# A change to a kernel

A Trainium2 kernel in raw Bass. Each change is traced through the code before it is run; then its result is given, and at the end why.

## The inputs

From the reference program:

~~~python
kernel_name = 'mk_flamingo_gated_d1_seqx_r4_e969a6'
~~~

The reference program's inputs, by name, type and shape:

~~~text
x: float32 [4, 512, 256]
ctx_1024: float32 [4, 512, 256]
g_xattn: float32 [1]
g_ffn: float32 [1]
L0_xattn_igate_w: float32 [8, 768]
L0_xattn_igate_b: float32 [8]
L0_xattn_fgate_w: float32 [8, 768]
L0_xattn_fgate_b: float32 [8]
L0_xattn_ln_scale: float32 [256]
L0_ffn_gate_w: float32 [8, 256]
L0_ffn_lb_bias: float32 [8]
L0_ffn_w1: float32 [8, 256, 256]
L0_ffn_w2: float32 [8, 256, 256]
L0_ffn_cfc: float32 [256, 256]
L0_ffn_cproj: float32 [256, 256]
~~~

## The kernel

This version passes the check below. Parts that the changes do not touch are left out, as marked.

~~~python
from contextlib import ExitStack
import numpy as np
# ... lines 3 to 8 stand in the diff
AX = mybir.AxisListType
P = 128
B, S, D = 4, 512, 256
NH, DH = 8, 32
C = S // P
KC = D // P
NBH = B * NH
HG = NH // 4
DV = DH + 1
GV = 4 * DV
E = 8
NE = E + 1
# ... lines 21 to 31 stand in the diff
            return es.enter_context(nc.sbuf_tensor(name, shape, dt))
        def sem(name):
            return es.enter_context(nc.semaphore(name))
        x_all = sb("x_all", [P, B, C, D])
# ... lines 36 to 42 stand in the diff
        w_stage = sb("w_stage", [P, 3, 2, KC, D])
        xT = qT2[:].rearrange("p t b k s -> p (t b k s)").bitcast(F32).rearrange("p (b k s) -> p b k s", b=B, k=KC)
# ... lines 45 to 50 stand in the diff
        pick3 = sb("pick3", [96, NBH], BF16)
        is_head = sb("is_head", [NBH, 4])
        head_rows = sb("head_rows", [NBH, P])
        is_group = sb("is_group", [NBH, B * HG])
# ... lines 55 to 58 left out
        before = sb("before", [P, E, E])
        consts = sb("consts", [P, D + E + 2])
        tanhs = sb("tanhs", [P, 2])
# ... lines 62 to 67 left out
        route = sb("route", [P, KC, E])
# ... lines 69 to 87 left out
        rs2 = sb("rs2", [P, 2, C])
        nb2 = sb("nb2", [P, 2, C])
        minus1 = sb("minus1", [P, C])
        k_wt = sb("k_wt", [P, C - 1, D])
        d_sb = sb("d_sb", [P, 2, S])
        p_sb = sb("p_sb", [P, PS, S])
# ... lines 94 to 98 left out
        h_n = sb("h_n", [P, C, D])
        zeros_c = h_n[:, 0].bitcast(BF16)
        lo_rows = p_sb[0:NBH, 0:2]
        relu_z = q_tok[:, :, :, :].rearrange("p a c d -> p a (c d)").rearrange("p a (h s) -> p a h s", h=KC)
        values = vaug[:].rearrange("p b c h d -> p (b c h d)")
# ... lines 104 to 117 stand in the diff
        l_ctx = [sem(f"l_ctx{b}") for b in range(B)]
        l_w = [sem(f"l_w{i}") for i in range(3)]
        l_gate, l_bias, l_consts, l_route = sem("l_gate"), sem("l_bias"), sem("l_consts"), sem("l_route")
        stored = sem("stored")
        g_step = sem("g_step")
        ident_ok, const_ok, ones_ok = sem("ident_ok"), sem("const_ok"), sem("ones_ok")
        before_ok = sem("before_ok")
        tanh_ok, gain_ok = sem("tanh_ok"), sem("gain_ok")
        pad_ok = sem("pad_ok")
        v_step = sem("v_step")
# ... lines 128 to 141 left out
        k_wt_ok, d_ok, exp_ok, qk_ok, p_ok, pv_ok = (
            sem(n) for n in ("k_wt_ok", "d_ok", "exp_ok", "qk_ok", "p_ok", "pv_ok"))
        local_ok, masked_ok, carry_ok, state_ok, inter_ok, scaled_ok, comb_ok = (
            sem(n) for n in ("local_ok", "masked_ok", "carry_ok", "state_ok", "inter_ok", "scaled_ok", "comb_ok"))
        n0_ok, n1_ok, n2_ok, n3_ok, hn_ok, stA_ok, mvA_ok, varA_ok, rsA_ok, hl_ok, gained_ok, x1_ok = (
            sem(n) for n in ("n0_ok", "n1_ok", "n2_ok", "n3_ok", "hn_ok", "stA_ok", "mvA_ok", "varA_ok", "rsA_ok", "hl_ok", "gained_ok", "x1_ok"))
# ... lines 148 to 158 stand in the diff
            def load_x(b):
                sp.dma_start(x_all[:, b], x[b].rearrange("(c p) d -> p c d", p=P)).then_inc(l_x[b], 16)
            def load_kT(b):
                sp.dma_start(kT_stage[:, b], ctxT[b].rearrange("(k p) s -> p k s", p=P)).then_inc(l_kT[b], 16)
# ... lines 163 to 196 left out
            with sp.Fori(2, B) as b:
                next_group(b, 0)
                for i in range(3):
                    if i == 2:
# ... lines 201 to 208 stand in the diff
        def _(gp):
            g = nc.gpsimd
            g.memset(ident[:], 0.0).then_inc(g_step, 1)
            gp.wait_ge(g_step, 1)
            g.affine_select(out=ident[:], in_=ident[:], compare_op=ALU.not_equal, fill=1.0, base=0,
                            pattern=[[-1, P]], channel_multiplier=1).then_inc(ident_ok, 1)
# ... lines 215 to 293 left out
            def add_residual(t):
                for half in range(2):
# ... lines 296 to 298 left out
                    g.tensor_tensor(h_n[:, at], h_n[:, at], ln_gain[:].unsqueeze(1).to_broadcast([P, 2, D]),
                                    ALU.mult).then_inc(gained_ok, 1)
                    gp.wait_ge(gained_ok, n)
                    g.tensor_tensor(x_all[:, t, at].rearrange("p c d -> p (c d)"),
                                    x_all[:, t, at].rearrange("p c d -> p (c d)"),
# ... lines 304 to 310 stand in the diff
                e = 3 * (b - 1) + i
                gp.wait_ge(w_hi_ok, e + 1)
                g.tensor_tensor(w_lo[:, e].rearrange("p a k d -> p (a k d)"),
                                w_stage[:, i].rearrange("p a k d -> p (a k d)"),
                                w_hi[:, e].rearrange("p a k d -> p (a k d)"), ALU.subtract).then_inc(w_ok, 1)
            gp.wait_ge(ex_ok, 1)
            gp.wait_ge(l_ctx[0], 16 * C)
            weigh_keys(0)
            g.memset(before[:], 1.0).then_inc(g_step, 1)
# ... lines 320 to 325 stand in the diff
            gp.wait_ge(mid_ok, 1)
            gp.wait_ge(l_ctx[1], 16 * C)
            weigh_keys(1)
            for b in range(1, B):
# ... lines 330 to 334 left out
                if b + 1 < B:
                    gp.wait_ge(l_ctx[b + 1], 16 * C)
# ... lines 337 to 364 stand in the diff
            def transpose_q(b):
                if b >= 2:
                    pe.wait_ge(q_lo_ok, KC * (b - 1))
                pe.wait_ge(q_ok, b + 1)
                for k in range(KC):
                    for c in range(C):
                        last = nc.tensor.transpose(bank[2 + 2 * (b % 2) + k][:, c * P:(c + 1) * P],
# ... lines 372 to 480 left out
            with pe.Fori(1, B) as b:
                batch(b, False)
            def transpose_x(b):
                lo = 2 * (b % 2)
                pe.wait_ge(xn_ok, b + 1)
# ... lines 486 to 565 stand in the diff
            act.wait_ge(l_consts, 16)
            s.activation(tanhs[:], consts[:, D + E:D + E + 2], ACT.Tanh).then_inc(tanh_ok, 1)
            s.preload_act_table_set("natural_log_exp_and_others")
            def normalise(to, data, rs, nb, done, chunks=range(C)):
                for c in chunks:
                    last = s.activation(to[:, c, :], data[:, c, :], ACT.Identity, bias=nb[:, c:c + 1], scale=rs[:, c:c + 1])
                if done is not None:
                    last.then_inc(done, 1)
# ... lines 574 to 625 left out
            def state_high(b, hg):
# ... lines 627 to 630 left out
                s.activation(state2[:, 0, hg], state[:, hg], ACT.Copy).then_inc(state_hi_ok, 1)
            def normaliseA(t, half):
                if half == 0:
                    act.wait_ge(rsA_ok, t + 1)
                normalise(h_n[:], h_n[:], rs2[:, 0], nb2[:, 0], hl_ok, (2 * half, 2 * half + 1))
# ... lines 636 to 642 stand in the diff
                    if j % 4 == 1:
                        state_high(b, j // 4)
                    if before and j in (0, 2, 4):
# ... lines 646 to 651 stand in the diff
            batch(1, 1)
            with act.Fori(2, B) as b:
                batch(b, 2)
            def copy_x(b):
                lo = 2 * (b % 2)
                for k in range(KC):
# ... lines 658 to 701 stand in the diff
            steps = [0]
            def step(ins):
                steps[0] += 1
                ins.then_inc(v_step, 1)
                dve.wait_ge(v_step, steps[0])
# ... lines 707 to 806 left out
            def group_combine(b, hg):
                n = b * HG + hg
                dve.wait_ge(inter_ok, n + 1)
                v.tensor_tensor(carried[:].rearrange("p c (h d) -> p c h d", h=4),
                                bank[6][:, 0:(C - 1) * GV].rearrange("p (c h d) -> p c h d", c=C - 1, h=4),
                                ex[:, 1:C, bass.ds(NBH + n * 4, 4)].unsqueeze(3).to_broadcast([P, C - 1, 4, DV]),
                                ALU.mult).then_inc(scaled_ok, 1)
                dve.wait_ge(pv_ok, (n + 1) * 4)
                h4 = h_sum[:, :, hg * 4:hg * 4 + 4, :].rearrange("p c h d -> p c (h d)")
                v.tensor_copy(h4[:, 0], bank[4][:, 0:GV])
                dve.wait_ge(scaled_ok, n + 1)
                v.tensor_tensor(h4[:, 1], bank[4][:, GV:2 * GV], carried[:, 0], ALU.add)
                v.tensor_tensor(h4[:, 2:4], bank[5][:, 0:2 * GV].rearrange("p (c g) -> p c g", c=2),
                                carried[:, 1:3], ALU.add).then_inc(comb_ok, 1)
# ... lines 821 to 895 left out
            with dve.Fori(2, B) as b:
                batch(b, 2)
            def low_x(b):
                lo = 2 * (b % 2)
                for k in range(KC):
# ... lines 901 to 947 stand in the diff
                    at = slice(2 * half, 2 * half + 2)
                    dve.wait_ge(hl_ok, 2 * t + half + 1)
                    step(v.tensor_tensor(h_n[:, at], h_n[:, at], ln_gain[:].unsqueeze(1).to_broadcast([P, 2, D]), ALU.mult))
# ... lines 951 to 1000 stand in the diff
    from concourse.bass_utils import run_bass_kernel_spmd
# ... lines 1002 to 1004 left out
    up = np.concatenate([halves(a(L0_ffn_cfc)[None]), halves(a(L0_ffn_w1))], 1)
    down = np.concatenate([halves(a(L0_ffn_cproj)[None]), halves(a(L0_ffn_w2))], 1)
    gates = np.concatenate([a(L0_xattn_igate_w), a(L0_xattn_fgate_w)], 0)
    arrays = {
# ... lines 1009 to 1013 left out
        "gate_b": np.stack([np.tile(a(L0_xattn_igate_b), B), np.tile(a(L0_xattn_fgate_b), B)], 1),
        "row": np.concatenate([a(L0_xattn_ln_scale), a(L0_ffn_lb_bias), a(g_xattn), a(g_ffn)])[None],
        "route_w": a(L0_ffn_gate_w).T.reshape(KC, P, E).transpose(1, 0, 2),
    }
    arrays = {n: np.ascontiguousarray(v) for n, v in arrays.items()}
# ... lines 1019 to 1024 stand in the diff
~~~

## The check

Each version is built for the chip and then run in the instruction-level simulator with its race detector on. The run must end, and the outputs must be finite and agree with the reference within bounds. A version can fail by a data race, a semaphore race, a deadlock, NaN or inf, wrong values, a read of memory that it has not written, or a refusal by the build. The simulator fills memory that was never written with NaN and refuses most reads of bytes that still belong to an earlier tile.

## Change 1, to the kernel above

~~~diff
--- before.py
+++ after.py
@@ -3,6 +3,8 @@
 import concourse.bass as bass
 from concourse import mybir
 F32 = mybir.dt.float32
+I32 = mybir.dt.int32
+U32 = mybir.dt.uint32
 BF16 = mybir.dt.bfloat16
 ALU = mybir.AluOpType
 ACT = mybir.ActivationFunctionType
@@ -21,11 +23,20 @@
 PS = 4
 LAG = 2
 MIXED = 3
+T = B * S
+UNIT = 256
+HALF = UNIT // P
+BLOCKS = T // UNIT + 1
+REGION = BLOCKS * UNIT
+NU = (2 * T + E * (UNIT - 1)) // UNIT
+ROW = D + 2
+XB, YB = 4, 3
+NOWHERE = 1 << 20
 LN_EPS, EPS, W_EPS = 1e-5, 1e-6, 1e-6
 SCALE = float(DH) ** -0.5
 NEG = -1e30
 LOWEST = -3.0e38
-def gated_block(nc, x, ctx, ctxT, experts, gate_w, gate_b, row, route_w, out):
+def gated_block(nc, x, ctx, ctxT, experts, gate_w, gate_b, row, route_w, xs, ys, out):
     es = ExitStack()
     with es:
         def sb(name, shape, dt=F32):
@@ -36,7 +47,7 @@
         qT2 = sb("qT2", [P, 2, B, KC, S], BF16)
         kT2 = sb("kT2", [P, 2, B, KC, S], BF16)
         q_pad = sb("q_pad", [P, 2, NH, S], BF16)
-        xn = sb("xn", [P, B, C, D])
+        img01 = sb("img01", [P, 2, C, 2, ROW])
         vaug = sb("vaug", [P, B, C, NH, DV])
         w_hi = sb("w_hi", [P, NE, 2, KC, D], BF16)
         w_lo = sb("w_lo", [P, NE, 2, KC, D], BF16)
@@ -45,6 +56,12 @@
         xT_hi, xT_lo = kT2[:, 0], kT2[:, 1]
         kT_stage = w_hi[:].rearrange("p e a k d -> p (e a k d)").bitcast(F32)[:, 0:B * KC * S]\
             .rearrange("p (b k s) -> p b k s", b=B, k=KC)
+        img2 = q_pad[:].rearrange("p t h s -> p (t h s)").bitcast(F32)[:, 0:C * 2 * ROW]\
+            .rearrange("p (c k d) -> p c k d", c=C, k=2)
+        img3 = w_stage[:].rearrange("p i a k d -> p (i a k d)")[:, 0:C * 2 * ROW]\
+            .rearrange("p (c k d) -> p c k d", c=C, k=2)
+        def img(b):
+            return img01[:, b] if not isinstance(b, int) or b < 2 else (img2, img3)[b - 2]
         ident = sb("ident", [P, P])
         ident_b = sb("ident_b", [P, P], BF16)
         mask = sb("mask", [P, C, P], BF16)
@@ -104,14 +121,49 @@
         sq = values[:, 0:KC * S].rearrange("p (h s) -> p h s", h=KC)
         sq_hi, sq_lo = (values[:, i * KC * S:(i + 1) * KC * S].bitcast(BF16)
                         .rearrange("p (t h s) -> p t h s", t=2, h=KC) for i in (1, 2))
-        logits = sb("logits", [P, B * C, E])
-        biased = sb("biased", [P, B * C, E])
-        lead, tied = (t[:, 0:2].rearrange("p a s -> p (a s)").rearrange("p (t n) -> p t n", t=B * C)
-                          for t in (d_sb, p_sb))
-        rank = sb("rank", [P, B * C, E])
-        probs = sb("probs", [P, B * C, E])
-        total = sb("total", [P, B * C])
-        weight = sb("weight", [P, B * C, NE])
+        unit_z, unit_sq = relu_z[:, :, 0], sq
+        unit_hi, unit_lo = (t[:, :, 0].rearrange("p u (h s) -> p u h s", h=KC) for t in (sq_hi, sq_lo))
+        y_sb = p_sb[:].rearrange("p a s -> p (a s)")[:, 0:YB * HALF * D].rearrange("p (u j d) -> p u j d", u=YB, j=HALF)
+        x_in = img01[:].rearrange("p b c k d -> p (b c k d)")[:, 0:XB * HALF * ROW].rearrange("p (u j d) -> p u j d", u=XB, j=HALF)
+        xu = q_pad[:].rearrange("p t h s -> p (t h s)")[:, 2 * C * 2 * ROW:][:, 0:4 * KC * UNIT]\
+            .rearrange("p (u t k s) -> p u t k s", u=2, t=2, k=KC)
+        y_tok = [t[:].rearrange("p t b k s -> p (t b k s)").bitcast(F32)
+                 .rearrange("p (b c k d) -> p b c k d", b=2, c=C, k=2) for t in (qT2, kT2)]
+        ltri = sb("ltri", [P, P], BF16)
+        ones_b = sb("ones_b", [P, P], BF16)
+        fill = sb("fill", [P, ROW])
+        logits = sb("logits", [P, B, C, E])
+        probs = sb("probs", [P, B, C, E])
+        biased = sb("biased", [P, C, E])
+        lead, tied = (t[:, 0:1].rearrange("p a s -> p (a s)")[:, at:at + C * E * E].rearrange("p (t n) -> p t n", t=C)
+                      for t, at in ((d_sb, 0), (d_sb, C * E * E)))
+        rank = sb("rank", [P, C, E])
+        chosen = sb("chosen", [P, C, E], BF16)
+        onehot = sb("onehot", [P, 2, C, E])
+        picked = sb("picked", [P, 2, C, E])
+        prob_k = sb("prob_k", [P, 2, C])
+        total = sb("total", [P, C])
+        pos = sb("pos", [P, C, E])
+        slot = sb("slot", [P, B, 2, C], I32)
+        base = sb("base", [P, E])
+        first_row = sb("first_row", [P, E])
+        first_row_i = sb("first_row_i", [P, E], I32)
+        multiples = sb("multiples", [P, E])
+        multiples_i = sb("multiples_i", [P, E], I32)
+        unit_no = sb("unit_no", [P, NU])
+        unit_no_i = sb("unit_no_i", [P, NU], I32)
+        count = sb("count", [1, E])
+        over = sb("over", [1, E, E])
+        n_units = sb("n_units", [1, E])
+        zeros8 = sb("zeros8", [1, E])
+        unit_end = sb("unit_end", [1, E])
+        jump = sb("jump", [1, E])
+        passed = d_sb[0:1, 1, 0:NU * E].rearrange("p (u e) -> p u e", u=NU)
+        n_passed = sb("n_passed", [1, NU])
+        block_of = sb("block_of", [1, NU])
+        tail_tab = sb("tail_tab", [1, E], I32)
+        block_tab = sb("block_tab", [1, 24], I32)
+        expert_tab = sb("expert_tab", [1, 24], I32)
         bank = [es.enter_context(nc.psum_tensor(f"bank{i}", [P, 512], F32)) for i in range(8)]
         l_x = [sem(f"l_x{b}") for b in range(B)]
         l_kT = [sem(f"l_kT{b}") for b in range(B)]
@@ -148,11 +200,19 @@
         stB_ok, mvB_ok, varB_ok, rsB_ok, xn_ok = (sem(n) for n in ("stB_ok", "mvB_ok", "varB_ok", "rsB_ok", "xn_ok"))
         w_hi_ok, w_ok = sem("w_hi_ok"), sem("w_ok")
         xT_psum, xT_hi_ok, xT_f_ok, xT_lo_ok = sem("xT_psum"), sem("xT_hi_ok"), sem("xT_f_ok"), sem("xT_lo_ok")
-        biased_ok, lead_ok = sem("biased_ok"), sem("lead_ok")
-        logit_psum, logit_ok, sel_exp_ok = (
-            sem(n) for n in ("logit_psum", "logit_ok", "sel_exp_ok"))
+        logit_psum, logit_ok, sel_exp_ok = (sem(n) for n in ("logit_psum", "logit_ok", "sel_exp_ok"))
+        chosen_ok, pos_psum, pos_free, slot_ok = (sem(n) for n in ("chosen_ok", "pos_psum", "pos_free", "slot_ok"))
+        route_const, fill_ok, row_ok, table_ok = (sem(n) for n in ("route_const", "fill_ok", "row_ok", "table_ok"))
         up_ok, relu_ok, hi_ok, sq_ok, lo_ok, down_ok, acc_ok = (
             sem(n) for n in ("up_ok", "relu_ok", "hi_ok", "sq_ok", "lo_ok", "down_ok", "acc_ok"))
+        sent, filled = sem("sent"), sem("filled")
+        l_unit = [sem(f"l_unit{i}") for i in range(XB)]
+        u_x, u_hi, u_lo, u_up, u_relu, u_sq_hi, u_sq, u_sq_lo, u_down = (
+            sem(n) for n in ("u_x", "u_hi", "u_lo", "u_up", "u_relu", "u_sq_hi", "u_sq", "u_sq_lo", "u_down"))
+        u_ya, u_yb = sem("u_ya"), sem("u_yb")
+        returned = [sem(f"returned{i}") for i in range(YB)]
+        l_y = [sem(f"l_y{b}") for b in range(B)]
+        y_first, y_ok = sem("y_first"), sem("y_ok")
         block = es.enter_context(nc.Block())
         @block.sync
         def _(sp):
@@ -201,8 +261,31 @@
                         next_group(b, 1)
                     sp.wait_ge(w_ok, 3 * (b - 2) + i + 2)
                     load_expert(b, i)
+            sp.wait_ge(fill_ok, 1)
+            sp.dma_start(xs[E * REGION:].rearrange("(j p) d -> p j d", p=P),
+                         fill[:].unsqueeze(1).to_broadcast([P, HALF, ROW])).then_inc(filled, 16)
+            sp.wait_ge(table_ok, 1)
+            tails = [sp.value_load(tail_tab[0:1, e:e + 1], min_val=e * REGION, max_val=e * REGION + T) for e in range(E)]
+            for e in range(E):
+                sp.dma_start(xs[bass.ds(tails[e], UNIT)].rearrange("(j p) d -> p j d", p=P),
+                             fill[:].unsqueeze(1).to_broadcast([P, HALF, ROW])).then_inc(filled, 16)
+            sp.wait_ge(table_ok, 2)
+            sp.wait_ge(filled, 16 * (E + 1))
+            sp.wait_ge(sent, 16 * 2 * C * B)
+            for u in range(NU):
+                at = sp.value_load(block_tab[0:1, u:u + 1], min_val=0, max_val=E * BLOCKS)
+                if u >= XB:
+                    sp.wait_ge(returned[(u - XB) % YB], 16 * HALF * ((u - XB) // YB + 1))
+                sp.dma_start(x_in[:, u % XB], xs[bass.ds(at * UNIT, UNIT)].rearrange("(j p) d -> p j d", p=P))\
+                    .then_inc(l_unit[u % XB], 16)
+            sp.wait_ge(acc_ok, B)
+            for i in range(YB):
+                sp.wait_ge(returned[i], 16 * HALF * len(range(i, NU, YB)))
             for b in range(B):
-                sp.wait_ge(acc_ok, (NE - 1) * B + b + 1)
+                sp.dma_start(y_tok[b // 2][:, b % 2], ys[b * S * 2:(b + 1) * S * 2].rearrange("(c p k) d -> p c k d", p=P, k=2))\
+                    .then_inc(l_y[b], 16)
+            for b in range(B):
+                sp.wait_ge(y_ok, b + 1)
                 sp.dma_start(out[b].rearrange("(c p) d -> p c d", p=P), x_all[:, b]).then_inc(stored, 16)
             sp.wait_ge(stored, 16 * B)
         @block.gpsimd
@@ -304,7 +387,7 @@
                                     h_n[:, at].rearrange("p c d -> p (c d)"), ALU.add).then_inc(x1_ok, 1)
             def expert_norm(t):
                 if t > 0:
-                    gp.wait_ge(xn_ok, t)
+                    gp.wait_ge(row_ok, t)
                 gp.wait_ge(mvB_ok, t + 1)
                 rsqrt(mv2[:, 1], rs2[:, 1], nb2[:, 1], varB_ok, negB_ok, t + 1, rsB_ok)
             def low_part(b, i):
@@ -320,6 +403,22 @@
             gp.wait_ge(g_step, 14)
             g.affine_select(out=before[:], in_=before[:], compare_op=ALU.is_gt, fill=0.0, base=0,
                             pattern=[[1, E], [-1, E]], channel_multiplier=0).then_inc(before_ok, 1)
+            g.memset(ones_b[:], 1.0).then_inc(g_step, 1)
+            g.memset(fill[:, 0:D], 0.0)
+            g.memset(fill[:, D + 1:], 0.0)
+            g.memset(fill[:, D:D + 1].bitcast(I32), NOWHERE).then_inc(fill_ok, 1)
+            gp.wait_ge(g_step, 15)
+            g.affine_select(out=ltri[:], in_=ones_b[:], compare_op=ALU.is_gt, fill=0.0, base=0,
+                            pattern=[[1, P]], channel_multiplier=-1).then_inc(route_const, 1)
+            g.iota(first_row_i[:], [[REGION, E]], base=0, channel_multiplier=0)
+            g.iota(multiples_i[:], [[UNIT, E]], base=0, channel_multiplier=0)
+            g.iota(unit_no_i[:], [[1, NU]], base=0, channel_multiplier=0).then_inc(g_step, 1)
+            gp.wait_ge(g_step, 16)
+            g.tensor_copy(first_row[:], first_row_i[:])
+            g.tensor_copy(base[:], first_row_i[:])
+            g.tensor_copy(multiples[:], multiples_i[:])
+            g.tensor_copy(unit_no[:], unit_no_i[:])
+            g.memset(zeros8[:], 0.0).then_inc(route_const, 1)
             g.memset(total[:], 0.0).then_inc(w_ok, 1)
             gp.wait_ge(gain_ok, 1)
             gp.wait_ge(am3_ok, 1)
@@ -337,28 +436,37 @@
                     weigh_keys(b + 1)
                 add_residual(b - 1)
                 low_part(b, 2)
-            def low_x(b):
-                gp.wait_ge(xT_f_ok, KC * (b + 1))
-                g.tensor_tensor(xT_lo[:, b].rearrange("p k s -> p (k s)"), xT[:, b].rearrange("p k s -> p (k s)"),
-                                xT_hi[:, b].rearrange("p k s -> p (k s)"), ALU.subtract).then_inc(xT_lo_ok, KC)
-            gp.wait_ge(xT_lo_ok, KC)
-            low_x(1)
+            def name_rows(b):
+                words = img(b)[:, :, :, D].bitcast(I32)
+                if b == 2:
+                    gp.wait_ge(qk_ok, B * NH)
+                g.iota(words, [[2 * P, C], [1, 2]], base=2 * b * S, channel_multiplier=2).then_inc(g_step, 1)
+            def send(b, k, c):
+                g.indirect_dma_start(
+                    out=xs, out_offset=bass.IndirectOffsetOnAxis(ap=slot[:, b, k, c:c + 1].bitcast(U32), axis=0),
+                    in_=img(b)[:, c, k, :], in_offset=None, bounds_check=E * REGION - 1, oob_is_err=False).then_inc(sent, 16)
             expert_norm(B - 2)
+            for b in range(B):
+                name_rows(b)
+            gp.wait_ge(g_step, 16 + B)
             attention_norm(B - 1)
-            low_x(2)
-            expert_norm(B - 1)
-            def compare(n, at):
-                count = len(range(C * B)[at])
-                gp.wait_ge(logit_ok, n + 1)
-                g.tensor_tensor(biased[:, at], logits[:, at],
-                                consts[:, D:D + E].unsqueeze(1).to_broadcast([P, count, E]), ALU.add).then_inc(biased_ok, 1)
-                gp.wait_ge(biased_ok, n + 1)
-                g.tensor_tensor(lead[:, at].rearrange("p t (j i) -> p t j i", j=E),
-                                biased[:, at].unsqueeze(2).to_broadcast([P, count, E, E]),
-                                biased[:, at].unsqueeze(3).to_broadcast([P, count, E, E]), ALU.subtract).then_inc(lead_ok, 1)
-            compare(0, slice(0, 3 * C))
-            low_x(B - 1)
-            compare(1, slice(3 * C, B * C))
+            for b in range(B):
+                gp.wait_ge(slot_ok, b + 1)
+                gp.wait_ge(row_ok, b + 1)
+                for k in range(2):
+                    for c in range(C):
+                        send(b, k, c)
+                    if b == 0 and k == 0:
+                        expert_norm(B - 1)
+            for u in range(NU):
+                gp.wait_ge(l_unit[u % XB], 16 * (u // XB + 1))
+                gp.wait_ge(u_ya, u + 1)
+                gp.wait_ge(u_yb, u + 1)
+                for j in range(HALF):
+                    g.indirect_dma_start(
+                        out=ys, out_offset=bass.IndirectOffsetOnAxis(ap=x_in[:, u % XB, j, D:D + 1].bitcast(U32), axis=0),
+                        in_=y_sb[:, u % YB, j, :], in_offset=None, bounds_check=2 * T - 1, oob_is_err=False)\
+                        .then_inc(returned[u % YB], 16)
         @block.tensor
         def _(pe):
             mm = nc.tensor.matmul
@@ -486,80 +594,140 @@
                 for k in range(KC):
                     for c in range(C):
                         last = nc.tensor.transpose(bank[lo + k][:, c * P:(c + 1) * P],
-                                                   xn[:, b, c, k * P:(k + 1) * P], ident[:])
+                                                   img(b)[:, c, 0, k * P:(k + 1) * P], ident[:])
                     last.then_inc(xT_psum, 1)
-            def router(b, to, at):
+            def router(b):
                 pe.wait_ge(xT_f_ok, KC * (b + 1))
+                if b >= 2:
+                    pe.wait_ge(pos_free, b - 1)
                 for c in range(C):
                     for k in range(KC):
-                        last = mm(to[:, at + c * E:at + (c + 1) * E], xT[:, b, k, c * P:(c + 1) * P], route[:, k, :],
+                        last = mm(bank[7 - b % 2][:, c * E:(c + 1) * E], xT[:, b, k, c * P:(c + 1) * P], route[:, k, :],
                                   start=(k == 0), stop=(k == KC - 1))
                 last.then_inc(logit_psum, 1)
-            def up(e, b):
-                n = e * B + b
+            def places(b):
+                to = bank[7 - b % 2]
+                pe.wait_ge(chosen_ok, b + 1)
+                pe.wait_ge(logit_ok, b + 1)
+                flat = chosen[:].rearrange("p c e -> p (c e)")
+                mm(to[:, 64:64 + C * E], ltri[:], flat, start=True, stop=False)
+                for c in range(C - 1):
+                    n = C - 1 - c
+                    mm(to[:, 64 + (c + 1) * E:64 + C * E].rearrange("p (c e) -> p c e", c=n), ones_b[:],
+                       chosen[:, c:c + 1, :].to_broadcast([P, n, E]), start=False, stop=(c == C - 2))
+                for c in range(C):
+                    last = mm(to[:, 128:128 + E], ones_b[:], chosen[:, c, :], start=(c == 0), stop=(c == C - 1))
+                last.then_inc(pos_psum, 1)
+            def up(b):
                 if b == 0:
-                    pe.wait_ge(w_ok, e + 2)
-                if not isinstance(n, int) or n >= 2:
-                    pe.wait_ge(relu_ok, KC * (n - 1))
+                    pe.wait_ge(w_ok, 2)
+                if b >= 2:
+                    pe.wait_ge(relu_ok, KC * (b - 1))
                 for h in range(KC):
                     for k in range(KC):
                         for m, (w, xx) in enumerate(((w_hi, xT_hi), (w_hi, xT_lo), (w_lo, xT_hi))):
-                            last = mm(bank[2 * (b % 2) + h][:], w[:, e, 0, k, h * P:(h + 1) * P], xx[:, b, k, :],
+                            last = mm(bank[2 * (b % 2) + h][:], w[:, 0, 0, k, h * P:(h + 1) * P], xx[:, b, k, :],
                                       start=(k == 0 and m == 0), stop=(k == KC - 1 and m == MIXED - 1))
                     last.then_inc(up_ok, 1)
-            def down(e, b):
-                n = e * B + b
-                pe.wait_ge(hi_ok, KC * (n + 1))
-                pe.wait_ge(lo_ok, KC * (n + 1))
-                if not isinstance(n, int) or n >= 2:
-                    pe.wait_ge(acc_ok, n - 1)
+            def down(b):
+                pe.wait_ge(hi_ok, KC * (b + 1))
+                pe.wait_ge(lo_ok, KC * (b + 1))
+                if b >= 1:
+                    pe.wait_ge(acc_ok, b)
                 for c in range(C):
                     for h in range(KC):
                         for m, (s, w) in enumerate(((sq_hi, w_hi), (sq_hi, w_lo), (sq_lo, w_hi))):
                             at = (c % 2) * D
-                            last = mm(bank[4 + 2 * (b % 2) + c // 2][:, at:at + D],
-                                      s[:, b % 2, h, c * P:(c + 1) * P], w[:, e, 1, h, :],
+                            last = mm(bank[4 + c // 2][:, at:at + D],
+                                      s[:, b % 2, h, c * P:(c + 1) * P], w[:, 0, 1, h, :],
                                       start=(h == 0 and m == 0), stop=(h == KC - 1 and m == MIXED - 1))
                 last.then_inc(down_ok, 1)
             def split_x(b):
                 pe.wait_ge(xT_hi_ok, KC * (b + 1))
                 pe.wait_ge(xT_lo_ok, KC * (b + 1))
+            def unit_transpose(u):
+                pe.wait_ge(l_unit[u % XB], 16 * (u // XB + 1))
+                if u >= 2:
+                    pe.wait_ge(u_lo, u - 1)
+                    pe.wait_ge(u_hi, u - 1)
+                for k in range(KC):
+                    for j in range(HALF):
+                        last = nc.tensor.transpose(bank[u % 2][:, (k * HALF + j) * P:(k * HALF + j + 1) * P],
+                                                   x_in[:, u % XB, j, k * P:(k + 1) * P], ident[:])
+                last.then_inc(u_x, 1)
+            def unit_up(u, e):
+                pe.wait_ge(u_hi, u + 1)
+                pe.wait_ge(u_lo, u + 1)
+                if u >= 2:
+                    pe.wait_ge(u_relu, u - 1)
+                for h in range(KC):
+                    for k in range(KC):
+                        for m, (w, part) in enumerate(((w_hi, 0), (w_hi, 1), (w_lo, 0))):
+                            last = mm(bank[2 + u % 2][:, h * UNIT:(h + 1) * UNIT], w[:, e, 0, k, h * P:(h + 1) * P],
+                                      xu[:, u % 2, part, k, :],
+                                      start=(k == 0 and m == 0), stop=(k == KC - 1 and m == MIXED - 1))
+                last.then_inc(u_up, 1)
+            def unit_down(u, e):
+                pe.wait_ge(u_sq_hi, u + 1)
+                pe.wait_ge(u_sq_lo, u + 1)
+                if u >= 2:
+                    pe.wait_ge(u_ya, u - 1)
+                    pe.wait_ge(u_yb, u - 1)
+                for j in range(HALF):
+                    for h in range(KC):
+                        for m, (s, w) in enumerate(((unit_hi, w_hi), (unit_hi, w_lo), (unit_lo, w_hi))):
+                            last = mm(bank[4 + 2 * j + u % 2][:, 0:D],
+                                      s[:, u % 2, h, j * P:(j + 1) * P], w[:, e, 1, h, :],
+                                      start=(h == 0 and m == 0), stop=(h == KC - 1 and m == MIXED - 1))
+                last.then_inc(u_down, 1)
             pe.wait_ge(exp_ok, B * NH)
             transpose_x(0)
             head_values(B - 1, NH - 2)
             head_values(B - 1, NH - 1)
             pe.wait_ge(p_ok, B * NH)
             transpose_x(1)
+            pe.wait_ge(l_route, 16)
+            pe.wait_ge(route_const, 2)
+            pe.wait_ge(comb_ok, HG * B)
+            router(0)
             split_x(0)
-            up(0, 0)
+            up(0)
+            router(1)
+            places(0)
             split_x(1)
-            up(0, 1)
-            pe.wait_ge(comb_ok, HG * B)
+            up(1)
             pe.wait_ge(relu_ok, KC)
             transpose_x(2)
-            down(0, 0)
-            down(0, 1)
-            pe.wait_ge(l_route, 16)
+            places(1)
+            down(0)
+            router(2)
+            down(1)
+            places(2)
+            pe.wait_ge(relu_ok, 2 * KC)
+            transpose_x(3)
             split_x(2)
-            up(0, 2)
-            pe.wait_ge(acc_ok, 1)
-            for b in range(3):
-                router(b, bank[4], b * C * E)
-            transpose_x(3)
-            pe.wait_ge(logit_ok, 1)
-            down(0, 2)
-            pe.wait_ge(acc_ok, 2)
-            router(3, bank[6], 0)
+            up(2)
+            router(3)
             split_x(3)
-            up(0, 3)
-            pe.wait_ge(logit_ok, 2)
-            with pe.Fori(1, NE) as e:
-                up(e, 0)
-                down(e - 1, B - 1)
-                for b in range(1, B):
-                    up(e, b)
-                    down(e, b - 1)
-            down(NE - 1, B - 1)
+            up(3)
+            places(3)
+            down(2)
+            down(3)
+            pe.wait_ge(w_ok, NE + 1)
+            pe.wait_ge(relu_ok, B * KC)
+            pe.wait_ge(acc_ok, B)
+            pe.wait_ge(table_ok, 2)
+            of = [pe.value_load(expert_tab[0:1, u:u + 1], min_val=1, max_val=E) for u in range(2)]
+            unit_transpose(0)
+            unit_transpose(1)
+            unit_up(0, of[0])
+            for u in range(NU):
+                if u + 2 < NU:
+                    of.append(pe.value_load(expert_tab[0:1, u + 2:u + 3], min_val=1, max_val=E))
+                    unit_transpose(u + 2)
+                if u + 1 < NU:
+                    unit_up(u + 1, of[u + 1])
+                unit_down(u, of[u])
         @block.scalar
         def _(act):
             s = nc.scalar
@@ -636,7 +804,9 @@
             def normaliseB(t, half):
                 if half == 0:
                     act.wait_ge(rsB_ok, t + 1)
-                normalise(xn[:, t], x_all[:, t], rs2[:, 1], nb2[:, 1], xn_ok if half else None, (2 * half, 2 * half + 1))
+                normalise(img(t)[:, :, 0, 0:D], x_all[:, t], rs2[:, 1], nb2[:, 1], xn_ok if half else None, (2 * half, 2 * half + 1))
+            def second_rows(t, half):
+                normalise(img(t)[:, :, 1, 0:D], x_all[:, t], rs2[:, 1], nb2[:, 1], row_ok if half else None, (2 * half, 2 * half + 1))
             def batch(b, before):
                 for j in range(NH):
                     head_exp(b, j)
@@ -646,6 +816,7 @@
                         high_part(b, j // 2)
                     if before > 1 and j in (3, 7):
                         normaliseB(b - 2, j // 4)
+                        second_rows(b - 2, j // 4)
                     if before and j in (5, 6):
                         normaliseA(b - 1, j - 5)
             batch(0, 0)
@@ -658,44 +829,76 @@
                     act.wait_ge(xT_psum, KC * b + k + 1)
                     s.activation(xT_hi[:, b, k, :], bank[lo + k][:], ACT.Copy).then_inc(xT_hi_ok, 1)
                     s.activation(xT[:, b, k, :], bank[lo + k][:], ACT.Copy).then_inc(xT_f_ok, 1)
-            def relu(e, b):
-                n = e * B + b
+            def relu(b):
                 for h in range(KC):
-                    act.wait_ge(up_ok, KC * n + h + 1)
-                    if not isinstance(n, int) or n >= 2:
-                        act.wait_ge(sq_ok, KC * (n - 2) + h + 1)
+                    act.wait_ge(up_ok, KC * b + h + 1)
+                    if b >= 2:
+                        act.wait_ge(sq_ok, KC * (b - 2) + h + 1)
                     s.activation(relu_z[:, b % 2, h, :], bank[2 * (b % 2) + h][:], ACT.Relu).then_inc(relu_ok, 1)
                 for h in range(KC):
-                    act.wait_ge(relu_ok, KC * n + h + 1)
-                    if not isinstance(n, int) or n >= 2:
-                        act.wait_ge(down_ok, n - 1)
+                    act.wait_ge(relu_ok, KC * b + h + 1)
+                    if b >= 2:
+                        act.wait_ge(down_ok, b - 1)
                     s.activation(sq_hi[:, b % 2, h, :], relu_z[:, b % 2, h, :], ACT.Square).then_inc(hi_ok, 1)
+            def copy_logits(b):
+                act.wait_ge(logit_psum, b + 1)
+                s.activation(logits[:, b].rearrange("p c e -> p (c e)"), bank[7 - b % 2][:, 0:C * E],
+                             ACT.Copy).then_inc(logit_ok, 1)
+                act.wait_ge(logit_ok, b + 1)
+                s.activation(probs[:, b], logits[:, b], ACT.Exp, scale=-1.0).then_inc(sel_exp_ok, 1)
             copy_x(0)
             copy_x(1)
-            relu(0, 0)
+            copy_logits(0)
+            relu(0)
+            copy_logits(1)
+            act.wait_ge(qk_ok, B * NH)
             normaliseB(B - 2, 0)
             normaliseB(B - 2, 1)
-            relu(0, 1)
-            copy_x(2)
             normaliseA(B - 1, 0)
             normaliseA(B - 1, 1)
-            def copy_logits(n, bank_of, chunks):
-                count = len(range(C * B)[chunks])
-                act.wait_ge(logit_psum, 3 if n == 1 else 4)
-                s.activation(logits[:, chunks].rearrange("p t e -> p (t e)"), bank_of[:, 0:count * E],
-                             ACT.Copy).then_inc(logit_ok, 1)
-                act.wait_ge(logit_ok, n)
-                s.activation(probs[:, chunks], logits[:, chunks], ACT.Exp, scale=-1.0).then_inc(sel_exp_ok, 1)
-            relu(0, 2)
+            relu(1)
+            second_rows(B - 2, 0)
+            second_rows(B - 2, 1)
+            copy_x(2)
+            copy_logits(2)
+            act.wait_ge(w_ok, NE + 1)
             normaliseB(B - 1, 0)
             normaliseB(B - 1, 1)
-            copy_logits(1, bank[4], slice(0, 3 * C))
+            second_rows(B - 1, 0)
+            second_rows(B - 1, 1)
             copy_x(3)
-            copy_logits(2, bank[6], slice(3 * C, B * C))
-            relu(0, 3)
-            with act.Fori(1, NE) as e:
-                for b in range(B):
-                    relu(e, b)
+            relu(2)
+            copy_logits(3)
+            relu(3)
+            def unit_high(u):
+                act.wait_ge(u_x, u + 1)
+                if u >= 2:
+                    act.wait_ge(u_up, u - 1)
+                s.activation(xu[:, u % 2, 0].rearrange("p k s -> p (k s)"), bank[u % 2][:], ACT.Copy).then_inc(u_hi, 1)
+            def unit_relu(u):
+                act.wait_ge(u_up, u + 1)
+                if u >= 2:
+                    act.wait_ge(u_sq, u - 1)
+                s.activation(unit_z[:, u % 2], bank[2 + u % 2][:], ACT.Relu).then_inc(u_relu, 1)
+                act.wait_ge(u_relu, u + 1)
+                if u >= 2:
+                    act.wait_ge(u_down, u - 1)
+                s.activation(unit_hi[:, u % 2].rearrange("p h s -> p (h s)"), unit_z[:, u % 2], ACT.Square).then_inc(u_sq_hi, 1)
+            def unit_y(u):
+                act.wait_ge(u_down, u + 1)
+                if u >= YB:
+                    act.wait_ge(returned[u % YB], 16 * HALF * (u // YB))
+                s.activation(y_sb[:, u % YB, 0], bank[4 + u % 2][:, 0:D], ACT.Copy,
+                             scale=x_in[:, u % XB, 0, D + 1:D + 2]).then_inc(u_ya, 1)
+            act.wait_ge(lo_ok, B * KC)
+            act.wait_ge(down_ok, B)
+            unit_high(0)
+            unit_high(1)
+            for u in range(NU):
+                unit_relu(u)
+                if u + 2 < NU:
+                    unit_high(u + 2)
+                unit_y(u)
         @block.vector
         def _(dve):
             v = nc.vector
@@ -901,47 +1104,115 @@
                     dve.wait_ge(xT_f_ok, KC * b + k + 1)
                     v.tensor_tensor(xT_lo[:, b, k, :], bank[lo + k][:], xT_hi[:, b, k, :],
                                     ALU.subtract).then_inc(xT_lo_ok, 1)
-            def square(e, b):
-                n = e * B + b
+            def square(b):
                 for h in range(KC):
-                    dve.wait_ge(relu_ok, KC * n + h + 1)
-                    if not isinstance(n, int) or n >= 1:
-                        dve.wait_ge(lo_ok, KC * (n - 1) + h + 1)
+                    dve.wait_ge(relu_ok, KC * b + h + 1)
+                    if b >= 1:
+                        dve.wait_ge(lo_ok, KC * (b - 1) + h + 1)
                     v.tensor_tensor(sq[:, h, :], relu_z[:, b % 2, h, :], relu_z[:, b % 2, h, :],
                                     ALU.mult).then_inc(sq_ok, 1)
                 for h in range(KC):
-                    dve.wait_ge(sq_ok, KC * n + h + 1)
-                    dve.wait_ge(hi_ok, KC * n + h + 1)
+                    dve.wait_ge(sq_ok, KC * b + h + 1)
+                    dve.wait_ge(hi_ok, KC * b + h + 1)
+                    if b >= 2:
+                        dve.wait_ge(down_ok, b - 1)
                     v.tensor_tensor(sq_lo[:, b % 2, h, :], sq[:, h, :], sq_hi[:, b % 2, h, :],
                                     ALU.subtract).then_inc(lo_ok, 1)
-            def accumulate(e, b):
-                n = e * B + b
-                dve.wait_ge(down_ok, n + 1)
-                if not isinstance(n, int) or n >= B:
-                    dve.wait_ge(acc_ok, n - B + 1)
+            def accumulate(b):
+                dve.wait_ge(down_ok, b + 1)
                 for c in range(C):
                     at = (c % 2) * D
-                    last = v.scalar_tensor_tensor(x_all[:, b, c, :], bank[4 + 2 * (b % 2) + c // 2][:, at:at + D],
-                                                  weight[:, b * C + c, bass.ds(e, 1)], x_all[:, b, c, :],
-                                                  ALU.mult, ALU.add)
+                    last = v.scalar_tensor_tensor(x_all[:, b, c, :], bank[4 + c // 2][:, at:at + D],
+                                                  tanhs[:, 1:2], x_all[:, b, c, :], ALU.mult, ALU.add)
                 last.then_inc(acc_ok, 1)
-            def weigh_experts(n, at):
-                count = len(range(C * B)[at])
-                dve.wait_ge(lead_ok, n)
-                step(v.scalar_tensor_tensor(tied[:, at], lead[:, at], 0.0, before[:].rearrange("p j i -> p (j i)")
-                                            .unsqueeze(1).to_broadcast([P, count, E * E]), ALU.is_equal, ALU.mult))
-                step(v.scalar_tensor_tensor(lead[:, at], lead[:, at], 0.0, tied[:, at], ALU.is_gt, ALU.add))
-                step(v.tensor_reduce(rank[:, at], lead[:, at].rearrange("p t (j i) -> p t j i", j=E), AX.X, ALU.add))
-                dve.wait_ge(sel_exp_ok, n)
-                step(v.tensor_scalar(probs[:, at], probs[:, at], 1.0, None, ALU.add))
-                step(v.reciprocal(probs[:, at], probs[:, at]))
-                step(v.scalar_tensor_tensor(probs[:, at], rank[:, at], 1.5, probs[:, at], ALU.is_lt, ALU.mult))
-                step(v.tensor_reduce(total[:, at], probs[:, at], AX.X, ALU.add))
-                step(v.tensor_scalar(total[:, at], total[:, at], W_EPS, None, ALU.add))
-                step(v.reciprocal(total[:, at], total[:, at]))
-                step(v.tensor_scalar(total[:, at], total[:, at], tanhs[:, 1:2], None, ALU.mult))
-                step(v.tensor_tensor(weight[:, at, 1:NE], probs[:, at], total[:, at].unsqueeze(2).to_broadcast([P, count, E]),
-                                     ALU.mult))
+            def choose(b):
+                dve.wait_ge(logit_ok, b + 1)
+                step(v.tensor_tensor(biased[:], logits[:, b], consts[:, D:D + E].unsqueeze(1).to_broadcast([P, C, E]), ALU.add))
+                step(v.tensor_tensor(lead[:].rearrange("p t (j i) -> p t j i", j=E),
+                                     biased[:].unsqueeze(2).to_broadcast([P, C, E, E]),
+                                     biased[:].unsqueeze(3).to_broadcast([P, C, E, E]), ALU.subtract))
+                step(v.scalar_tensor_tensor(tied[:], lead[:], 0.0, before[:].rearrange("p j i -> p (j i)")
+                                            .unsqueeze(1).to_broadcast([P, C, E * E]), ALU.is_equal, ALU.mult))
+                step(v.scalar_tensor_tensor(lead[:], lead[:], 0.0, tied[:], ALU.is_gt, ALU.add))
+                step(v.tensor_reduce(rank[:], lead[:].rearrange("p t (j i) -> p t j i", j=E), AX.X, ALU.add))
+                if b >= 1:
+                    dve.wait_ge(pos_psum, b)
+                v.tensor_scalar(chosen[:], rank[:], 1.5, None, ALU.is_lt).then_inc(chosen_ok, 1)
+                v.tensor_scalar(onehot[:, 0], rank[:], 0.0, None, ALU.is_equal)
+                step(v.tensor_scalar(onehot[:, 1], rank[:], 1.0, None, ALU.is_equal))
+            def weigh(b):
+                dve.wait_ge(sel_exp_ok, b + 1)
+                step(v.tensor_scalar(probs[:, b], probs[:, b], 1.0, None, ALU.add))
+                step(v.reciprocal(probs[:, b], probs[:, b]))
+                step(v.tensor_tensor(picked[:], onehot[:], probs[:, b].unsqueeze(1).to_broadcast([P, 2, C, E]), ALU.mult))
+                step(v.tensor_reduce(prob_k[:], picked[:], AX.X, ALU.add))
+                step(v.scalar_tensor_tensor(total[:], prob_k[:, 0], W_EPS, prob_k[:, 1], ALU.add, ALU.add))
+                step(v.reciprocal(total[:], total[:]))
+                step(v.tensor_scalar(total[:], total[:], tanhs[:, 1:2], None, ALU.mult))
+                if b == 2:
+                    dve.wait_ge(qk_ok, B * NH)
+                if b == 3:
+                    dve.wait_ge(w_ok, NE + 1)
+                step(v.tensor_tensor(img(b)[:, :, :, D + 1].rearrange("p c k -> p k c"), prob_k[:],
+                                     total[:].unsqueeze(1).to_broadcast([P, 2, C]), ALU.mult))
+            def place(b):
+                at = bank[7 - b % 2]
+                dve.wait_ge(pos_psum, b + 1)
+                step(v.tensor_tensor(pos[:], at[:, 64:64 + C * E].rearrange("p (c e) -> p c e", c=C),
+                                     base[:].unsqueeze(1).to_broadcast([P, C, E]), ALU.add))
+                v.tensor_tensor(base[:], at[:, 128:128 + E], base[:], ALU.add).then_inc(pos_free, 1)
+                step(v.tensor_tensor(picked[:], onehot[:], pos[:].unsqueeze(1).to_broadcast([P, 2, C, E]), ALU.mult))
+                v.tensor_reduce(pos[:, 0:2, 0:C], picked[:], AX.X, ALU.add).then_inc(v_step, 1)
+                steps[0] += 1
+                dve.wait_ge(v_step, steps[0])
+                v.tensor_copy(slot[:, b], pos[:, 0:2, 0:C]).then_inc(slot_ok, 1)
+            def tables():
+                dve.wait_ge(pos_free, B)
+                v.tensor_copy(tail_tab[:], base[0:1]).then_inc(table_ok, 1)
+                step(v.tensor_tensor(count[:], base[0:1], first_row[0:1], ALU.subtract))
+                step(v.tensor_tensor(over[:], count[:].unsqueeze(2).to_broadcast([1, E, E]),
+                                     multiples[0:1].unsqueeze(1).to_broadcast([1, E, E]), ALU.is_gt))
+                step(v.tensor_reduce(n_units[:], over[:], AX.X, ALU.add))
+                v.tensor_scalar(jump[:], n_units[:], -1.0, float(BLOCKS), ALU.mult, ALU.add)
+                step(v.tensor_tensor_scan(unit_end[:], n_units[:], zeros8[:], 0.0, ALU.add, ALU.add))
+                step(v.tensor_tensor(passed[:], unit_end[:].unsqueeze(1).to_broadcast([1, NU, E]),
+                                     unit_no[0:1].unsqueeze(2).to_broadcast([1, NU, E]), ALU.is_le))
+                step(v.tensor_reduce(n_passed[:], passed[:], AX.X, ALU.add))
+                v.tensor_scalar(expert_tab[:, 0:NU], n_passed[:], float(E - 1), 1.0, ALU.min, ALU.add)
+                step(v.tensor_tensor(passed[:], passed[:], jump[:].unsqueeze(1).to_broadcast([1, NU, E]), ALU.mult))
+                step(v.tensor_reduce(block_of[:], passed[:], AX.X, ALU.add))
+                step(v.tensor_tensor(block_of[:], block_of[:], unit_no[0:1], ALU.add))
+                v.tensor_scalar(block_tab[:, 0:NU], block_of[:], float(E * BLOCKS), None, ALU.min).then_inc(table_ok, 1)
+            def unit_low(u):
+                dve.wait_ge(u_hi, u + 1)
+                if u >= 2:
+                    dve.wait_ge(u_up, u - 1)
+                v.tensor_tensor(xu[:, u % 2, 1].rearrange("p k s -> p (k s)"), bank[u % 2][:],
+                                xu[:, u % 2, 0].rearrange("p k s -> p (k s)"), ALU.subtract).then_inc(u_lo, 1)
+            def unit_square(u):
+                dve.wait_ge(u_relu, u + 1)
+                if u >= 2:
+                    dve.wait_ge(u_sq_lo, u - 1)
+                v.tensor_tensor(unit_sq[:, u % 2], unit_z[:, u % 2], unit_z[:, u % 2], ALU.mult).then_inc(u_sq, 1)
+                dve.wait_ge(u_sq, u + 1)
+                dve.wait_ge(u_sq_hi, u + 1)
+                if u >= 2:
+                    dve.wait_ge(u_down, u - 1)
+                v.tensor_tensor(unit_lo[:, u % 2].rearrange("p h s -> p (h s)"), unit_sq[:, u % 2],
+                                unit_hi[:, u % 2].rearrange("p h s -> p (h s)"), ALU.subtract).then_inc(u_sq_lo, 1)
+            def unit_y(u):
+                dve.wait_ge(u_down, u + 1)
+                if u >= YB:
+                    dve.wait_ge(returned[u % YB], 16 * HALF * (u // YB))
+                v.tensor_scalar(y_sb[:, u % YB, 1], bank[6 + u % 2][:, 0:D], x_in[:, u % XB, 1, D + 1:D + 2], None,
+                                ALU.mult).then_inc(u_yb, 1)
+            def combine(b):
+                y = y_tok[b // 2][:, b % 2]
+                dve.wait_ge(l_y[b], 16)
+                for k in range(2):
+                    v.tensor_tensor(x_all[:, b], x_all[:, b], y[:, :, k, :], ALU.add).then_inc((y_first, y_ok)[k], 1)
+                    if k == 0:
+                        dve.wait_ge(y_first, b + 1)
             def last_residual():
                 t = B - 1
                 for half in range(2):
@@ -951,50 +1222,60 @@
                     v.tensor_tensor(x_all[:, t, at].rearrange("p c d -> p (c d)"),
                                     x_all[:, t, at].rearrange("p c d -> p (c d)"),
                                     h_n[:, at].rearrange("p c d -> p (c d)"), ALU.add).then_inc(x1_ok, 1)
-            low_x(0)
-            group_combine(B - 1, 1)
+            dve.wait_ge(route_const, 2)
+            dve.wait_ge(before_ok, 1)
             statsB(B - 2, 0)
             statsB(B - 2, 1)
             dve.wait_ge(stB_ok, 2 * (B - 1))
             meanB()
+            low_x(0)
+            group_combine(B - 1, 1)
             norm_max(B - 1)
             norm_eps(B - 1)
             norm_divide(B - 1)
             statsA(B - 1)
             dve.wait_ge(stA_ok, B)
             meanA()
-            step(v.tensor_copy(weight[:, :, 0], tanhs[:, 1:2].to_broadcast([P, B * C])))
-            square(0, 0)
-            square(0, 1)
-            accumulate(0, 0)
+            choose(0)
+            weigh(0)
+            place(0)
+            low_x(1)
             last_residual()
             dve.wait_ge(rsB_ok, B - 1)
             statsB(B - 1, 0)
             statsB(B - 1, 1)
             dve.wait_ge(stB_ok, 2 * B)
             meanB()
-            accumulate(0, 1)
-            square(0, 2)
-            dve.wait_ge(before_ok, 1)
-            weigh_experts(1, slice(0, 3 * C))
-            square(0, 3)
-            accumulate(0, 2)
-            square(1, 0)
-            accumulate(0, 3)
-            square(1, 1)
-            accumulate(1, 0)
-            weigh_experts(2, slice(3 * C, B * C))
-            square(1, 2)
-            accumulate(1, 1)
-            square(1, 3)
-            accumulate(1, 2)
-            with dve.Fori(2, NE) as e:
-                square(e, 0)
-                accumulate(e - 1, B - 1)
-                for b in range(1, B):
-                    square(e, b)
-                    accumulate(e, b - 1)
-            accumulate(NE - 1, B - 1)
+            choose(1)
+            weigh(1)
+            place(1)
+            square(0)
+            square(1)
+            accumulate(0)
+            low_x(2)
+            choose(2)
+            weigh(2)
+            place(2)
+            accumulate(1)
+            low_x(3)
+            square(2)
+            choose(3)
+            weigh(3)
+            place(3)
+            tables()
+            square(3)
+            accumulate(2)
+            accumulate(3)
+            dve.wait_ge(down_ok, B)
+            unit_low(0)
+            unit_low(1)
+            for u in range(NU):
+                unit_square(u)
+                if u + 2 < NU:
+                    unit_low(u + 2)
+                unit_y(u)
+            for b in range(B):
+                combine(b)
 def kernel(x, ctx_1024, g_xattn, g_ffn, L0_xattn_igate_w, L0_xattn_igate_b, L0_xattn_fgate_w, L0_xattn_fgate_b,
            L0_xattn_ln_scale, L0_ffn_gate_w, L0_ffn_lb_bias, L0_ffn_w1, L0_ffn_w2, L0_ffn_cfc, L0_ffn_cproj):
     import concourse.bacc as bacc
@@ -1019,6 +1300,8 @@
     nc = bacc.Bacc("TRN2", target_bir_lowering=False, num_devices=1)
     args = {n: nc.dram_tensor(n, v.shape, F32, kind="ExternalInput").ap() for n, v in arrays.items()}
     out = nc.dram_tensor("out", (B, S, D), F32, kind="ExternalOutput").ap()
-    gated_block(nc, out=out, **args)
+    xs = nc.dram_tensor("xs", (E * REGION + UNIT, ROW), F32).ap()
+    ys = nc.dram_tensor("ys", (2 * T, D), F32).ap()
+    gated_block(nc, xs=xs, ys=ys, out=out, **args)
     r = run_bass_kernel_spmd(nc, [arrays], core_ids=[0])
     return r.results[0]["out"]
~~~

### Trace

1. Inventory of the diff.
- Header: T=2048, UNIT=256, HALF=2, BLOCKS=9, REGION=2304, ROW=258, XB=4, YB=3; NU=(4096+2040)//256=23.
- Buffers: `xn` becomes `img01`. `img2` and `xu` sit in `q_pad`, `img3` in `w_stage`, `x_in` in `img01`, `y_sb` in `p_sb`, `y_tok` in `qT2`/`kT2`, `lead`/`tied`/`passed` in `d_sb`. Small routing tensors are added, `weight` goes.
- Semaphores: `biased_ok`, `lead_ok` go; routing, unit, `sent`, `filled`, `returned`, `l_unit`, `l_y` arrive.
- sync: fills, unit loads, `ys` loads, output. gpsimd: constants, row names, scatters. tensor: router and `places` in banks 7/6, units in banks 0-7. scalar and vector: new tail order, choose/weigh/place/tables, unit halves, combine.
- kernel: DRAM `xs` and `ys`.

2. Overlay sizes. `q_pad` has 8192 bf16 elements. `img2` takes 2064 fp32, that is 4128 bf16; `xu` runs 4128 to 6176. `w_stage` has 3072 fp32 against 2064. `x_in` needs 4*2*258=2064, exactly `img01[:, 0]`. `y_sb` needs 1536 of 2048. `y_tok` needs 4096 fp32, exactly `qT2`. `lead` takes 0:256 and `tied` 256:512 of one `d_sb` row; `passed` takes 184 of the other. All fit. Named additions come to about 3.6 KB against about 1.4 KB removed; net growth is about 2.3 KB. The total includes tensors left out and cannot be formed.

3. Can new images land on live data? `img2` writers each wait: gpsimd `qk_ok, B * NH`, scalar the same before `normaliseB(B - 2, 0)`, vector the same in `weigh(2)`. For `img3`, `w_ok` totals 1+9=10=NE+1; scalar and vector wait for it, and gpsimd issues `name_rows(3)` after its own last `low_part`, which waited `w_hi_ok`, and after `expert_norm(B - 2)`, where it waits for `varB_ok` and `negB_ok`, posted by its own instructions behind that `low_part`. In the Fori, `img(b-2)` takes b-2=0,1 only, inside `img01`.

4. `rs2[:, 1]` now has two readers per batch. `expert_norm(t)` waits `row_ok, t`, posted by the second half of `second_rows`, which follows both `normaliseB` halves on scalar. Closed.

5. Gpsimd constants. `g_step` goes 14, 15 (`ones_b`), 16 (third iota), 20 after four names, and the waits are 15, 16, 16+B. `fill_ok` rides the third memset. The Trainium skill warns that consecutive Pool instructions do not synchronise cores, but each instruction completes only when all eight cores have signalled, and each core takes its shares in order; the copies after the iotas stay on their own partitions and follow a wait. `ltri` keeps 1 where j-p>0, so as stationary operand it gives counts of earlier tokens.

6. PSUM groups in `places`. The router starts clear bits but old groups are complete. `ltri` writes 64:96 with start. The three `ones_b` matmuls write 72:96, 80:96, 88:96 without start; their bits are set, so they add. Columns 128:136 then start, clearing bits but not data. By the skill's PSUM page only bits are cleared, so 64:96 stays readable. Counts are exact: 0/1 bf16 inputs, fp32 sums.

7. Banks 7/6. `router(0)` waits `comb_ok, 8`, after the last carried read of bank 6. `places(b)` waits `logit_ok, b+1`, so scalar has left the bank. `router(2)` waits `pos_free, 1`, posted by the second bank read in `place(0)`; the first read is before it in order and was waited on. `router(3)` waits 2. Banks 0/1: `up(0)` follows split 0 and `router(0)`'s `xT_f_ok`; `transpose_x(2)` follows `relu_ok, 2`; banks 2/3: `transpose_x(3)` follows `relu_ok, 4`. `down(b)` uses banks 4/5 each time and waits `acc_ok, b`.

8. Does the tail deadlock? Vector: low_x 0, combine, choose/place 0, low_x 1, last_residual. `place(0)` needs `places(0)`, which needs only `chosen_ok` 1, `logit_ok` 1 and `up(0)` before it. `last_residual` needs scalar `normaliseA(3)`, ahead of `relu(1)`, and gpsimd `attention_norm(3)`, ahead of every send. `place(1)` needs `places(1)` after `transpose_x(2)`, which needs `xn_ok` 3 and `relu_ok` 2; both precede `relu(1)`. `expert_norm(3)` follows the first four sends, needs `row_ok` 3 and `mvB_ok` 4; vector posts the latter before `choose(1)`, scalar the former after `relu(1)`. Later, `choose(3)` needs `copy_logits(3)` after `relu(2)`, which needs `up(2)`; `router(3)` follows `up(2)` with `pos_free` 2 already posted. `place(3)` needs `up(3)`, whose `split_x(3)` has low_x 3 done. No cycle. The inner lines of `statsB` and the batches are left out, so its move ahead of `low_x(0)` is judged only by gpsimd's `add_residual(2)`, which lies inside its batch 3.

9. Vector dependences. `base` is rewritten with `pos_free` and read by the next `place`; a later `step` on the same FIFO queue was waited for in between. `chosen` is rewritten after `pos_psum, b`. `total` was memset by gpsimd; `weigh(0)` follows logits that depend on gpsimd's later `rsB_ok`. `consts` read by vector follows `logit_ok` from scalar, which waited `l_consts`.

10. Routing tables. With counts c_e, n_e=ceil(c_e/256), at most 8; sums at most 23. The scan gives running ends. For unit u, `passed` marks finished experts; block = u + sum(9-n_i), which is 9e plus the local unit. Unused units give at least 72 and are capped to 72, the filler block; `expert_tab` is capped at 8 and `w_hi` has nine entries. The last load ends at 72*256+256, the size of `xs`.

11. Are unwritten `xs` rows read? Each region's tail of 256 rows starts at final `base`, at most e*2304+2048, ending within its region. Sends write rows below it, so fills and sends are disjoint. The load waits `filled` 144 (nine DMAs) and `sent` 512 (32 sends), both full totals.

12. Row identity: the iota is 2*b*S+256c+2p+k, matching `"(c p k) d -> p c k d"`. All 4096 rows of `ys` get one writer. Filler rows hold NOWHERE, above `bounds_check`, and are skipped. Column D+1 is written by `weigh` before `slot_ok`; column D by iota before g_step 20; both are in order before the sends, which also wait `row_ok`.

13. Unit ring, u=0..3: loads are unguarded, after all sends. u=4 waits `returned[0]` 32, unit 0. u=7 waits `returned[0]` 64, unit 3. u=22 waits `returned[0]` at 16*2*7=224, unit 18. Could unit 3's increments fill unit 0's count? Both `unit_y(3)` wait `returned[0]` 32 before writing, and unit 3's scatter waits both. So no. `l_unit[s]` is refilled only after the former unit's scatter, which itself waited for that load.

14. Unit engines. PE at u: transpose u+2, up u+1, down u. Transpose u+2 needs unit u-2 returned, whose down is already past. Scalar at u: relu, high u+2, y u; high u+2 needs `u_up, u+1`, already issued. Banks 0/1 wait `u_hi`/`u_lo`, 2/3 `u_relu`, 4-7 both y semaphores. Scalar reads 4/5, vector 6/7: separate banks. First reuse of `unit_z` waits `lo_ok, 8`, of `unit_hi` `down_ok, 4`. No cycle for the middle or u=22.

15. Final loads: `acc_ok, B` implies the last `xT` readers are finished; `returned` totals are 256, 256, 240 for 8, 8, 7 units. `combine` waits `l_y`, then `y_first`; output waits `y_ok`. In-place adds give shared plus two weighted experts; shared scale `tanhs[:, 1:2]` and the total's tanh factor match the old weights.

16. Weighing. No fault was found. The riskiest access is the dynamic unit load over `xs` and over `img01`; it is closed by `sp.wait_ge(sent, 16 * 2 * C * B)` with the `filled` wait. Residual risk lies in left-out lines, register and space limits, and the builder's treatment of dynamic addresses. The forecast is a pass.

Verdict before the run: it passes the check (chance of passing: 77 in 100).

### Result

The version passed the check. It also gave the right result on a Trainium2 chip.

## Why change 1 passed

A near version failed with a data race:

~~~text
PsumBankConflict: PSUM bank conflict (core 0): Activation READ(bank4) and the earlier DVE READ(bank4) both use PSUM bank 4, partitions 0-31, and nothing orders them: the earlier instruction is DVE instruction #393 and engine Activation is only synchronized with DVE instructions through #391.
[cut]
~~~

From that version to this one:

~~~diff
--- before.py
+++ after.py
@@ -677,5 +677,5 @@
                     for h in range(KC):
                         for m, (s, w) in enumerate(((unit_hi, w_hi), (unit_hi, w_lo), (unit_lo, w_hi))):
-                            last = mm(bank[4 + u % 2][:, j * D:(j + 1) * D],
+                            last = mm(bank[4 + 2 * j + u % 2][:, 0:D],
                                       s[:, u % 2, h, j * P:(j + 1) * P], w[:, e, 1, h, :],
                                       start=(h == 0 and m == 0), stop=(h == KC - 1 and m == MIXED - 1))
@@ -1205,5 +1205,5 @@
                 if u >= YB:
                     dve.wait_ge(returned[u % YB], 16 * HALF * (u // YB))
-                v.tensor_scalar(y_sb[:, u % YB, 1], bank[4 + u % 2][:, D:2 * D], x_in[:, u % XB, 1, D + 1:D + 2], None,
+                v.tensor_scalar(y_sb[:, u % YB, 1], bank[6 + u % 2][:, 0:D], x_in[:, u % XB, 1, D + 1:D + 2], None,
                                 ALU.mult).then_inc(u_yb, 1)
             def combine(b):
~~~

The easiest place to break is the hand-off of one unit's two result halves to two engines. Both `unit_y` functions wait `wait_ge(u_down, u + 1)` and, from unit 3 on, the `returned` count of an earlier unit, so nothing orders scalar's PSUM read against vector's. What keeps them safe is placement: `bank[4 + 2 * j + u % 2][:, 0:D]` puts half 0 in bank 4 or 5, read by scalar, and half 1 in bank 6 or 7, read by `bank[6 + u % 2][:, 0:D]` on vector.

The near version put both halves in `bank[4 + u % 2]`, in disjoint columns. Its message reports an Activation read and an earlier DVE read of bank 4, partitions 0-31, with nothing between them. The message names no source line; the pair is likely the two `unit_y` reads of one even unit, since the two differing lines are exactly this placement.

The deciding rule is in the message and in the Trainium skill's page "PSUM — Partial Sum Buffer": two engines may not touch one bank and quadrant at once, read against read and disjoint columns included. Bank reuse two units later is held by the waits on `u_ya` and `u_yb` in `unit_down`. The near version on a chip: not run.

The trace in hindsight. The forecast was right. Step 14 decided it: "Scalar reads 4/5, vector 6/7: separate banks", together with both y semaphores before a bank is reused. Step 16 ranked another access, the dynamic unit load, as the riskiest; the near version broke at step 14's place.

Step 15 is false in one number: "`returned` totals are 256, 256, 240 for 8, 8, 7 units". Seven units give 16 * 2 * 7 = 224, which is what `16 * HALF * len(range(i, NU, YB))` waits for.

Step 8 is too narrow in saying that `places(0)` needs only `chosen_ok` 1, `logit_ok` 1 and `up(0)` before it. `router(1)` also stands before it and waits `xT_f_ok` 4; scalar posts that in `copy_x(1)`, whose `transpose_x(1)` is earlier on the tensor queue, so no cycle follows.

Step 2 left the space total open and step 8 left the inner lines of `statsB` and the batches open; step 16 kept doubts about registers and dynamic addresses. The build, the simulator pass and the correct chip result settle these for this version.

To carry over. When a change splits one matmul result between ScalarE and VectorE and both wait only for the matmul, check that their halves lie in different PSUM banks (or quadrants). Disjoint columns and read-only access do not make one bank safe.
